# A change to a kernel

A Trainium2 kernel in raw Bass. Each change is traced through the code before it is run; then its result is given, and at the end why.

## The inputs

From the reference program:

~~~python
kernel_name = 'mk_gnn_preln_d1_gnn_r32_9c816e'
~~~

The reference program's inputs, by name, type and shape:

~~~text
x: float32 [3125, 128]
src: int32 [103125]
dst: int32 [103125]
edge_attr_16: float32 [103125, 16]
L0_gnn_W1: float32 [5, 256, 256]
L0_gnn_B1: float32 [5, 256]
L0_gnn_BNW: float32 [5, 256]
L0_gnn_BNB: float32 [5, 256]
L0_gnn_W2: float32 [5, 128, 256]
L0_gnn_B2: float32 [5, 128]
L0_gnn_EW: float32 [5, 128, 16]
L0_gnn_EB: float32 [5, 128]
~~~

## The kernel

This version passes the check below. Parts that the changes do not touch are left out, as marked.

~~~python
import concourse.bass as bass
from concourse import mybir
from contextlib import ExitStack
P = 128
N_NODES, D = 3125, 128
N_EDGES, EDGE_F = 103125, 16
HID = 2 * D
LAYERS = 5
EPS = 1e-5
NODE_TILES = -(-N_NODES // P)
LAST_ROWS = N_NODES - (NODE_TILES - 1) * P
REC = 1 + EDGE_F
GW = 3
SG = 6
SC = SG * GW
COLS = 25 * 7 * SC
STRIPS = COLS // SC
GROUPS = COLS // GW
CHUNKS = 7
CW = COLS // CHUNKS
CSTRIPS = CW // SC
WIN_G = P
WIN = 2 * P
STEP = 8
AW = NODE_TILES * GW
AP = AW + 1
SLOTS = 2
DST_SLOTS = 2
CNT_BANKS = 3
FIRSTS = -(-N_EDGES // WIN) - 1
LIN = (FIRSTS + 1) * WIN
PAIRS = LIN + WIN
FAR = 1 << 20
STRIPS0, GB = 10, 126
BLOCK0 = STRIPS0 * SG
BLOCKS = 1 + -(-(GROUPS - BLOCK0) // GB)
KEYG = BLOCK0 + (BLOCKS - 1) * GB
CHUNK_GROUPS = GROUPS // CHUNKS
OV = 2
KEYS = KEYG + OV * CHUNKS
ROW_TILES = 33
RUN = 11
TILES = ROW_TILES * NODE_TILES
STEPS = -(-(-(-N_EDGES // P)) // RUN)
DW = 40
LEAD = 6
ATTR_PARTS = ((0, 2), (2, 4), (4, 9), (9, 16), (16, 25))
DST_ROWS = (13, 12)
ORDER = -(-N_EDGES // P)
SELF_TILE = TILES
BATCH = 5
PAD_TILES = TILES + NODE_TILES
BATCHES = PAD_TILES // BATCH
UNITS = -(-NODE_TILES // 4)
UW = 4 * P
TERMS = 6
SK = TERMS * REC
PIECES = 2
# ... lines 59 to 64 stand in the diff
ACT = mybir.ActivationFunctionType
F32, BF16, FP16, I32 = mybir.dt.float32, mybir.dt.bfloat16, mybir.dt.float16, mybir.dt.int32
AX = mybir.AxisListType
W1A, W2T, B1, BNW, BNB, B2 = 0, 256, 512, 514, 516, 518
WP_COLS = 646
W1B, EWB = 0, 256
MP_COLS = 256 + SK
PLUS1, S_A, S_B, M_A, M_B, EPSC, ZERO, STACK = 0, 1, 2, 3, 4, 5, 6, 8
C_COLS = STACK + SK
ds = bass.ds
STAGE, DST_AT, TAB_AT, X_AT, ATTR_AT = 616, 1640, 1706, 1772, 2028
SUMS_AT, SQUARES_AT, SHIFT_AT, NORM_AT = 7, 20, 34, 36
PICK_AT, OV_KEYS_AT, CHECK_AT = 32, 45, 74
PAIR = 2
OV_AT = (56, 60, 74, 98, 124, 148, 170)
SPARE_ROWS, LO_AT = 6, 2250
AGG0_AT, AGG0_SPAN = 68, 106
class Steps:
    def __init__(self, engine, sem, base=0):
        self.engine, self.sem, self.base, self.n = engine, sem, base, 0
    def then(self, ins):
        self.n += 1
        ins.then_inc(self.sem, 1)
        self.engine.wait_ge(self.sem, self.base + self.n)
def in_block(b):
    return BLOCK0 if b == 0 else GB
def base_of(b):
    return 0 if b == 0 else BLOCK0 + (b - 1) * GB
def block_of(u):
    return 0 if u < STRIPS0 else 1 + (u - STRIPS0) // (GB // SG)
def starts_strip(b):
    return b + 6 if b >= 2 else -1
def keys_strip(b):
    return 2 * b + 14 if b >= 2 else 3
def strip_at(u):
    return u + sum(at <= u for at in OV_AT)
def batch_at(u):
    return u // PAIR + sum(at <= u for at in OV_AT)
def overflow_batch(c):
    return OV_AT[c] // PAIR + sum(at < OV_AT[c] for at in OV_AT)
def last_counted(n):
    for c in range(CHUNKS):
        if overflow_batch(c) == n:
            return overflow_at(c)
    return max(strip_at(u) for u in range(STRIPS) if batch_at(u) == n)
def overflow_at(c):
    return OV_AT[c] + sum(at < OV_AT[c] for at in OV_AT)
def window_of(i, q):
    return P * (i // 3) + 43 * (i % 3) + 4 * q - 17
def last_step(c):
    return max(i for i in range(STEPS) if window_of(i, 0) < (c + 1) * CW)
def step_strip(i):
    return max(i - LEAD, 0)
def ln_tiles(u, at):
    return range(2 * (u - at), min(2 * (u - at) + 2, NODE_TILES)) if at <= u else ()
def diag_pieces():
    pieces = []
    for k in range(NODE_TILES):
        a, end = k * P, min((k + 1) * P, COLS)
        while a < end:
            b = min(end, (a // CW + 1) * CW)
            pieces.append((k, a, b))
            a = b
    return pieces
def agg0_steps(u):
    n = CHUNKS * NODE_TILES - NODE_TILES
    return [(j // NODE_TILES, j % NODE_TILES) for j in range(n) if AGG0_AT + j * AGG0_SPAN // n == u]
def gin_program(nc, x, first, dst_lin, pair_lin, order, dst_win, src, dst, attr, consts, wpack, mpack, out, rest_dram, starts, picks):
    assert COLS % CHUNKS == 0 and CW % SC == 0 and CHUNKS % 2 == 1 and UNITS % 2 == 1
    assert SG * AW <= 512 and PAD_TILES % BATCH == 0 and TILES * P >= N_EDGES and STEPS * RUN <= TILES
    with ExitStack() as whole:
        def sem(name):
            return whole.enter_context(nc.semaphore(name))
        def sb(ctx, name, shape, dt):
            return ctx.enter_context(nc.sbuf_tensor(name, shape, dt))
        banks = [whole.enter_context(nc.psum_tensor(f"bank{i}", [P, 512], F32)) for i in range(8)]
        adj_t = sb(whole, "adj", [P, NODE_TILES * COLS], BF16)
        adj = adj_t[:, :].rearrange("p (k c) -> p k c", k=NODE_TILES)
        hp_t = sb(whole, "h_pieces", [P, NODE_TILES * PIECES * D], FP16)
        hp = hp_t[:, :].rearrange("p (k s f) -> p k s f", k=NODE_TILES, s=PIECES)
# ... lines 145 to 153 left out
        def half_of(s):
            return hp[UPPER * s:UPPER * s + LAST_ROWS, NODE_TILES - 1, 0, :]
# ... lines 156 to 159 left out
        def rest_view(c, w):
            return h1[:, 0, :].bitcast(BF16)[:, ds(c * (2 * LW), w)]
# ... lines 162 to 178 left out
        with ExitStack() as ctx:
# ... lines 180 to 184 left out
            iota_lo = sb(ctx, "iota_lo", [P, P], BF16)
# ... lines 186 to 211 left out
            a_oh = [carve(PAIR * SG * AP) for _ in range(SLOTS)]
            key_lo = carve(KEYS * 2).rearrange("p (g t) -> p g t", t=2)
            sums = agg0[0:REC, 0:CW]
            at = CW
            dst_oh = agg0[:, at:at + DST_SLOTS * RUN * DW].rearrange("p (b x) -> p b x", b=DST_SLOTS)
            at += DST_SLOTS * RUN * DW
            piece = agg0[0:SK, at:at + CW // 2].bitcast(BF16)
            at += CW // 2
            iota_d = agg0[:, at:at + DW]
            assert at + DW <= 4 * CW and LO_AT >= 5 * CW
# ... lines 222 to 233 left out
            ov_lo = adj[0:CHUNKS, SPARE_ROWS - 1, ATTR_AT:ATTR_AT + n_ov]
            ov_a = adj[0:CHUNKS, SPARE_ROWS - 1, ATTR_AT + n_ov:ATTR_AT + 2 * n_ov]
# ... lines 236 to 245 left out
            def lo_st(b):
                return adj[0:in_block(b), 2 * b + 1, STAGE + 4 * WIN_G:STAGE + 5 * WIN_G]
            def a_st(b):
                return adj[0:in_block(b), 2 * b + 1, STAGE + 5 * WIN_G:STAGE + 6 * WIN_G]
# ... lines 250 to 257 left out
            def squares(k):
                return adj[:, 21 + k // 8, STAGE + k % 8 * D:STAGE + (k % 8 + 1) * D]
# ... lines 260 to 279 left out
            s_iota = sem("iotas_made")
# ... lines 281 to 321 left out
            cnt_ps, att_ps, stack_ps, agg0_ps = banks[0:CNT_BANKS], banks[3:5], banks[5], banks[6:8]
            PIECES_OWN = diag_pieces()
            def out_view(u):
                return adj[:, :, ds(u * SC, SC)].rearrange("p k (g m) -> p k g m", g=SG)
# ... lines 326 to 332 left out
            def own_before(c):
                return sum(b <= (c + 1) * CW for _, _, b in PIECES_OWN)
            def agg0_products(k, c, bank, stop):
                for s in pieces_of(k):
                    last = nc.tensor.matmul(bank[:, 0:CW], hp[:, k, s, :], adj[:, k, ds(c * CW, CW)],
# ... lines 338 to 347 left out
            with nc.Block() as block:
                @block.sync
                def _(sp):
# ... lines 351 to 393 left out
                    for c in range(CHUNKS):
# ... lines 395 to 398 left out
                        sp.dma_start(adj[UPPER:UPPER + LAST_ROWS, NODE_TILES - 1, c * CW:(c + 1) * CW],
                                     adj[0:LAST_ROWS, NODE_TILES - 1, c * CW:(c + 1) * CW]).then_inc(s_copy, 16)
                    sp.wait_ge(s_copy, 16 * CHUNKS)
                @block.gpsimd
                def _(pool):
# ... lines 404 to 407 left out
                    nc.gpsimd.iota(thr[:, BLOCKS:BLOCKS + 1], [[0, 1]], base=0, channel_multiplier=CW,
# ... lines 409 to 415 left out
                    nc.gpsimd.iota(iota_lo[:, :], [[1, P]], base=0, channel_multiplier=0,
                                   allow_small_or_imprecise_dtypes=True)
                    nc.gpsimd.iota(iota_d, [[1, DW]], base=0, channel_multiplier=0,
                                   allow_small_or_imprecise_dtypes=True).then_inc(s_iota, 1)
# ... lines 420 to 438 left out
                    def low_piece(i):
                        pool.wait_ge(s_hi, i + 1)
                        nc.gpsimd.tensor_tensor(units(hp, i)[:, :, 1, :], units(x_st, i), units(hp, i)[:, :, 0, :],
                                                ALU.subtract).then_inc(hp_done, 1)
                    def add_own(n):
                        k, a, b = PIECES_OWN[n]
                        pool.wait_ge(s_ev, strip_at(-(-b // SC) - 1) + 1)
                        nc.gpsimd.tensor_tensor(adj[:, k, a:b], adj[:, k, a:b], ident[:, a - k * P:b - k * P],
                                                ALU.add).then_inc(s_own, 1)
                    def add_overflow(c):
                        if c == 0:
                            pool.wait_ge(s_pcol, 16)
                        cols = [pool.value_load(ov_col[0:1, n:n + 1], min_val=c * CW, max_val=(c + 1) * CW - GW)
# ... lines 452 to 456 left out
                        for i, col in enumerate(cols):
                            nc.gpsimd.tensor_tensor(adj[:, :, ds(col, GW)], adj[:, :, ds(col, GW)],
# ... lines 459 to 491 left out
                def _(dve):
# ... lines 493 to 551 left out
                    def one_hots(n, g, tiles):
                        if n >= SLOTS:
                            dve.wait_ge(s_cnt, last_counted(n - SLOTS) + 1)
                        equal(lo_oh[n % SLOTS][:, 0:tiles * P], iota_lo, key_lo[:, g:g + tiles], P, tiles)
# ... lines 556 to 571 left out
                    dve.wait_ge(s_iota, 1)
# ... lines 573 to 616 left out
                            dve.wait_ge(s_hi, UNITS)
                            V.tensor_tensor(half_of(1), x_st[0:LAST_ROWS, NODE_TILES - 1, :], half_of(0),
                                            ALU.subtract).then_inc(hp_done, 1)
                        if u == CHECK_AT:
                            dve.wait_ge(s_order, 32)
                            dve.wait_ge(s_step, STEPS)
                            steps.then(V.tensor_scalar(beyond, rel_d, 0.0, None, ALU.add, ALU.max, accum_out=off[:, :]))
                            steps.then(V.tensor_scalar(beyond, rel_d, 0.0, None, ALU.add, ALU.min, accum_out=at_least[:, 2:3]))
                        for h in range(2):
                            if u == CHECK_AT + 1 + h:
                                steps.then(V.tensor_tensor(moved, order_st(h)[:, 1:], order_st(h)[:, 0:ORDER // 2],
                                                           ALU.subtract))
                                steps.then(V.tensor_scalar(moved, moved, 0.0, None, ALU.add, ALU.min,
                                                           accum_out=at_least[:, h:h + 1]))
                        if u == CHECK_AT + 3:
                            steps.then(V.tensor_scalar(bad[:, 1:2], off[:, :], float(DW), None, ALU.is_ge))
                            steps.then(V.tensor_reduce(off[:, :], at_least[:, :], AX.X, ALU.min))
                            steps.then(V.tensor_scalar(bad[:, 0:1], off[:, :], 0.0, None, ALU.is_lt))
                            V.tensor_reduce(bad[:, 4:5], bad[:, 0:4], AX.X, ALU.add).then_inc(s_bad, 1)
                        if u == CHECK_AT + 8:
                            dve.wait_ge(s_all, 1)
                            V.tensor_scalar(flag[:, :], stack_ps[0:1, 0:1], 0.5, None, ALU.is_ge).then_inc(s_flag, 1)
                    dve.wait_ge(l_wp, 16)
                    w1 = wp[:, W1A:W1A + HID]
                    V.tensor_scalar(w1, w1, 1.0 / LN_SCALE, None, ALU.mult).then_inc(w1_scaled, 1)
                    dve.wait_ge(m_ps, 1)
                    edge_weight_pieces(V, steps, mt0, stack_ps)
                @block.tensor
                def _(pe):
                    def transpose_keys(bank, at, st, n):
                        return nc.tensor.matmul(bank[:, at:at + n], st, ident[0:n, 0:n], start=(at == 0), stop=True,
                                                skip_group_check=True)
                    def transposes(b):
                        pe.wait_ge(s_key, 2 * b + 2)
                        if b >= 2:
                            pe.wait_ge(s_kout, 2 * b - 2)
                        bank = agg0_ps[b % 2]
                        if b < BLOCKS:
                            transpose_keys(bank, 0, lo_st(b), in_block(b))
                            last = transpose_keys(bank, GB, a_st(b), in_block(b))
                        else:
                            for n, st in enumerate((ov_lo, ov_a)):
                                for i in range(OV):
                                    last = transpose_keys(bank, n * GB + i * CHUNKS, st[:, i * WIN_G:(i + 1) * WIN_G], CHUNKS)
                        last.then_inc(s_tr, 1)
                    def counts(n, batch, first, tiles):
                        pe.wait_ge(s_oh, batch + 1)
                        if n >= CNT_BANKS:
                            pe.wait_ge(s_ev, n - CNT_BANKS + 1)
                        lo = lo_oh[batch % SLOTS][:, first * P:(first + tiles) * P]
                        a = a_oh[batch % SLOTS][:, first * AP:(first + tiles) * AP]
                        for g in range(tiles):
                            last = nc.tensor.matmul(cnt_ps[n % CNT_BANKS][:, g * AW:(g + 1) * AW], lo[:, g * P:(g + 1) * P],
                                                    a[:, g * AP:g * AP + AW], start=(g == 0), stop=True,
                                                    skip_group_check=True)
                        last.then_inc(s_cnt, 1)
                    def attr_step(i):
                        pe.wait_ge(s_doh, i + 1)
                        k = i // 3
                        for m, (a, _) in enumerate(ATTR_PARTS):
                            if i == 3 * a:
                                pe.wait_ge(s_attr[m], 16)
                        for q in range(RUN):
                            t = (i % 3) * RUN + q
                            c0 = window_of(i, q)
                            for c in range(CHUNKS):
                                a, b = max(c0, c * CW), min(c0 + DW, (c + 1) * CW)
                                if a >= b:
                                    continue
                                opens = c not in begun
                                if opens:
                                    begun.add(c)
                                    if c >= 2:
                                        pe.wait_ge(s_sums, c - 1)
                                last = nc.tensor.matmul(att_ps[c % 2][0:REC, a - c * CW:b - c * CW],
                                                        attr_i[:, k, t * REC:(t + 1) * REC],
                                                        dst_oh[:, i % DST_SLOTS, q * DW + a - c0:q * DW + b - c0],
                                                        start=opens, stop=True, skip_group_check=True)
                        last.then_inc(s_step, 1)
                        for c in range(CHUNKS):
# ... lines 697 to 702 stand in the diff
                    for u in range(STRIPS):
                        for c in range(CHUNKS):
                            if u == OV_AT[c]:
                                counts(overflow_at(c), overflow_batch(c), 0, OV)
                        for b in range(1, BLOCKS):
                            if u == keys_strip(b) + 1:
                                transposes(b)
                        if u == OV_KEYS_AT + 1:
                            transposes(BLOCKS)
                        counts(strip_at(u), batch_at(u), u % PAIR * SG, SG)
                        if u + LEAD < STEPS:
                            attr_step(u + LEAD)
                        for c in range(CHUNKS):
                            if u == step_strip(last_step(c)) + 2:
                                pe.wait_ge(s_sums, c + 1)
                                if c >= 1:
                                    pe.wait_ge(s_s6, c)
                                stack(CW).then_inc(s_stk, 1)
                            if u == step_strip(last_step(c)) + 4:
                                pe.wait_ge(s_diag_m, 1)
                                pe.wait_ge(s_pc, 2 * c + 1)
                                take_off(diag_a, CW).then_inc(s_stk, 1)
                            if u == step_strip(last_step(c)) + 6:
                                pe.wait_ge(s_pc, 2 * c + 2)
                                take_off(diag_b, CW).then_inc(s_stk, 1)
                        if u == CHECK_AT + 6:
                            pe.wait_ge(s_bad, 1)
                            pe.wait_ge(s_s6, CHUNKS)
                            nc.tensor.matmul(stack_ps[0:1, 0:1], bad[:, 4:5], ones[:, :], start=True, stop=True,
                                             skip_group_check=True).then_inc(s_all, 1)
                        for c, k in agg0_steps(u):
                            if k == 0:
                                pe.wait_ge(s_own, own_before(c))
                                pe.wait_ge(s_ov, OV * (c + 1))
                                pe.wait_ge(hp_done, UNITS)
                                if c >= 2:
                                    pe.wait_ge(s_agg0_ev, c - 1)
                            if k == NODE_TILES - 1:
                                pe.wait_ge(s_copy, 16 * (c + 1))
                            last = agg0_products(k, c, agg0_ps[c % 2], k == NODE_TILES - 1)
                            if k == NODE_TILES - 1:
                                last.then_inc(s_agg0, 1)
                    c = CHUNKS - 1
                    pe.wait_ge(l_mp, 16)
                    pe.wait_ge(s_flag, 1)
                    edge_weight_product(pe, stack_ps).then_inc(m_ps, 1)
                    pe.wait_ge(s_own, len(PIECES_OWN))
                    pe.wait_ge(s_ov, OV * CHUNKS)
                    pe.wait_ge(s_agg0_ev, c - 1)
                    for k in range(NODE_TILES):
                        if k == NODE_TILES - 1:
# ... lines 754 to 759 stand in the diff
                        act.wait_ge(s_tr, b + 1)
                        for n, out in enumerate((key_lo, key_a)):
                            if b < BLOCKS:
                                src_ps = agg0_ps[b % 2][:, n * GB:n * GB + in_block(b)]
                                nc.scalar.activation(out[:, base_of(b):base_of(b) + in_block(b)],
                                                     src_ps.unsqueeze(2).to_broadcast([P, in_block(b), 2]),
                                                     ACT.Copy).then_inc(s_kout, 1)
                            else:
                                src_ps = agg0_ps[b % 2][:, n * GB:n * GB + OV * CHUNKS].rearrange("p (i c) -> p c i", i=OV)
                                nc.scalar.activation(out[:, KEYG:KEYG + OV * CHUNKS].rearrange("p (c i) t -> p c i t", i=OV),
                                                     src_ps.unsqueeze(3).to_broadcast([P, CHUNKS, OV, 2]),
                                                     ACT.Copy).then_inc(s_kout, 1)
                    def normalise(k):
                        nc.scalar.activation(x_st[:, k, :], x_st[:, k, :], ACT.Relu, bias=ln_shift[:, k:k + 1],
                                             scale=ln_rstd[:, k:k + 1]).then_inc(s_y, 1)
                    def high_piece(i):
                        act.wait_ge(s_y, min(4 * i + 4, NODE_TILES))
                        nc.scalar.activation(units(hp, i)[:, :, 0, :], units(x_st, i), ACT.Copy).then_inc(s_hi, 1)
                    def chunk_out(c):
                        act.wait_ge(s_agg0, c + 1)
                        if c == 5:
                            act.wait_ge(s_cnt, strip_at(STRIPS - 1) + 1)
                        nc.scalar.activation(agg0[:, c * CW:(c + 1) * CW], agg0_ps[c % 2][:, 0:CW],
                                             ACT.Copy).then_inc(s_agg0_ev, 1)
                    keys_out(0)
                    for u in range(STRIPS):
                        for c in range(CHUNKS):
                            if u == OV_AT[c]:
                                n = overflow_at(c)
                                act.wait_ge(s_cnt, n + 1)
                                if c >= 1:
                                    act.wait_ge(s_ov, OV * c)
                                nc.scalar.activation(ov_st, cnt_ps[n % CNT_BANKS][:, 0:OV * AW],
                                                     ACT.Copy).then_inc(s_ev, 1)
                        n = strip_at(u)
                        act.wait_ge(s_cnt, n + 1)
                        nc.scalar.activation(out_view(u), bank_view(n % CNT_BANKS), ACT.Copy).then_inc(s_ev, 1)
                        for b in range(1, BLOCKS):
                            if u == keys_strip(b) + 1:
                                keys_out(b)
                        if u == OV_KEYS_AT + 1:
                            keys_out(BLOCKS)
                        for c in range(CHUNKS):
                            at = u - step_strip(last_step(c))
                            if at == 1:
                                act.wait_ge(s_att, c + 1)
                                if c >= 1:
                                    act.wait_ge(s_stk, 3 * c - 2)
                                nc.scalar.activation(sums, att_ps[c % 2][0:REC, 0:CW], ACT.Copy).then_inc(s_sums, 1)
                            if at == 3:
                                if c == 0:
                                    act.wait_ge(l_c, 16)
                                act.wait_ge(s_stk, 3 * c + 1)
                                stacked_out(piece, CW).then_inc(s_pc, 1)
                            if at == 5:
                                act.wait_ge(s_stk, 3 * c + 2)
                                stacked_out(piece, CW).then_inc(s_pc, 1)
                            if at == 7:
                                act.wait_ge(s_stk, 3 * c + 3)
                                stacked_out(s6[:, c * CW:(c + 1) * CW], CW).then_inc(s_s6, 1)
                        for k in ln_tiles(u, SUMS_AT):
                            if k == 0:
                                act.wait_ge(s_x, 32)
                            nc.scalar.activation(x_st[:, k, :], x_st[:, k, :], ACT.Copy, accum_out=ln_sum[:, k:k + 1]
                                                 ).then_inc(s_sum, 1)
                            if k == NODE_TILES - 1:
                                act.wait_ge(s_sum, NODE_TILES)
                                nc.scalar.activation(ln_minus, ln_sum, ACT.Copy, scale=-1.0 / D).then_inc(s_minus, 1)
                        for k in ln_tiles(u, SQUARES_AT):
                            if k == 0:
                                act.wait_ge(s_minus, 1)
                            nc.scalar.activation(squares(k), x_st[:, k, :], ACT.Square, bias=ln_minus[:, k:k + 1],
                                                 accum_out=ln_sq[:, k:k + 1]).then_inc(s_mv, 1)
                            if k == NODE_TILES - 1:
                                act.wait_ge(s_mv, NODE_TILES)
                                nc.scalar.activation(ln_sd, ln_sq, ACT.Sqrt, bias=cst[:, EPSC:EPSC + 1], scale=1.0 / D
                                                     ).then_inc(s_sd, 1)
                        k = u - NORM_AT
                        if 0 <= k < NODE_TILES:
                            if k == 0:
# ... lines 840 to 858 left out
            g_src, g_d, g_hi = (carve(BATCH, I32) for _ in range(3))
            g_rel, g_clip = (carve(SG * BATCH, F32).rearrange("p (g j) -> p g j", g=SG) for _ in range(2))
# ... lines 861 to 882 left out
            with nc.If(general > 0):
                with nc.Block() as block:
                    @block.sync
                    def _(sp):
# ... lines 887 to 903 left out
                        sp.dma_start(adj[UPPER:UPPER + LAST_ROWS, NODE_TILES - 1, :],
                                     adj[0:LAST_ROWS, NODE_TILES - 1, :]).then_inc(s_gcopy, 16)
                        sp.wait_ge(s_gcopy, 32)
                        with sp.Fori(0, CHUNKS) as c:
                            with sp.Fori(0, NODE_TILES) as k:
                                sp.wait_ge(s_gfree, c * NODE_TILES + k + 1)
                                sp.dma_start(rest_view(0, CW), rest_dram[:, ds(k * COLS + c * CW, CW)]).then_inc(s_gload, 16)
                    @block.gpsimd
                    def _(pool):
# ... lines 913 to 917 left out
                    def _(dve):
                        V = nc.vector
                        dve.wait_ge(s_gset, 1)
                        with dve.Fori(0, STRIPS) as u:
                            with dve.Fori(0, BATCHES) as t:
# ... lines 923 to 935 left out
                                equal(g_lo, iota_lo, g_klo, P, BATCH)
# ... lines 937 to 953 left out
                    def _(pe):
                        def batch(u, t, first_batch):
# ... lines 956 to 962 left out
                            for j in range(BATCH):
                                last = nc.tensor.matmul(att_ps[0][0:REC, 0:SC], g_attr[:, j * REC:(j + 1) * REC],
# ... lines 965 to 981 left out
                        with pe.Fori(0, CHUNKS) as c:
                            for k in range(NODE_TILES):
                                agg0_products(k, c, agg0_ps[0], False)
                            for k in range(NODE_TILES):
                                pe.wait_ge(s_gload, (c * NODE_TILES + k + 1) * 16)
                                for s in pieces_of(k):
                                    last = nc.tensor.matmul(agg0_ps[0][:, 0:CW], hp[:, k, s, :], rest_view(0, CW), start=False,
# ... lines 989 to 994 left out
                    def _(act):
                        with act.Fori(0, STRIPS) as u:
                            act.wait_ge(s_gcnt, (u + 1) * BATCHES)
                            nc.scalar.activation(out_view(u), bank_view(0), ACT.Copy)
                            nc.scalar.activation(sums[:, 0:SC], att_ps[0][0:REC, 0:SC], ACT.Copy).then_inc(s_gev, 1)
# ... lines 1000 to 1005 left out
                        with act.Fori(0, CHUNKS) as c:
                            act.wait_ge(s_gagg, c + 1)
                            nc.scalar.activation(agg0[:, ds(c * CW, CW)], agg0_ps[0][:, 0:CW], ACT.Copy).then_inc(s_gagg_ev, 1)
        with ExitStack() as ctx:
            aggT = sb(ctx, "aggT", [P, LW], F32)
# ... lines 1011 to 1016 left out
            small = sb(ctx, "bn_small", [P, 22], F32)
            mv = small[:, 0:4].rearrange("p (h s) -> p h s", h=2)
            ab = small[:, 4:8]
            mean_b, sd, rstd, scale, shift, ms, ub = (small[:, a:a + 2] for a in range(8, 22, 2))
            x_res = hp_t[:, 0:2 * NODE_TILES * D].bitcast(F32).rearrange("p (k f) -> p k f", k=NODE_TILES)
            agg_ps, w2_ps = banks[0:2], banks[2:4]
            w1_ps = [banks[4:6], banks[6:8]]
            l_x = sem("residual_loaded")
            rest_loaded = sem("count_rest_loaded")
            rest_free = sem("count_rest_buffer_free")
            ones_done = sem("ones_made")
            w_chain = sem("weights_chain")
            uw_done = sem("bound_parts_done")
            bound = sem("bound_summed")
            w2_scaled = sem("w2_scaled")
            agg_done = sem("agg_done")
            agg_ev = sem("agg_evacuated")
            w1_done = sem("w1_done")
            h1_ev = sem("h1_evacuated")
            st_done = sem("bn_stats_done")
            st_last = sem("bn_stats_complete")
            mv_done = sem("bn_moments_done")
            sd_done = sem("bn_deviation_done")
            relu0_done = sem("first_unit_second_half_done")
            bn_c = sem("bn_chain")
            bn_ready = sem("bn_ready")
            relu_done = sem("relu_done")
            w2_done = sem("w2_done")
            t_done = sem("bias_added")
            hi_done = sem("high_piece_done")
            o_done = sem("out_added")
            o_st = sem("out_stored")
            BN_STEPS = 4
            WSTEPS, M_STEPS = 16, 4
            def tiles_of(u):
                return 1 if u == UNITS - 1 else 4
            def rows_of(u):
                return LAST_ROWS if u == UNITS - 1 else P
            def unit_view(half, u):
                k, r = tiles_of(u), rows_of(u)
                if u == UNITS - 1:
                    return aggT[0:r, half * D:(half + 1) * D].rearrange("p (k f) -> p k f", k=k)
                return h1[0:r, half, u * UW:u * UW + k * P].rearrange("p (k f) -> p k f", k=k)
            def w2_view(u):
                k, r = tiles_of(u), rows_of(u)
                return w2_ps[u % 2][0:r, 0:k * P].rearrange("p (k f) -> p k f", k=k)
            def hp_view(u, piece):
                k, r = tiles_of(u), rows_of(u)
                return hp[0:r, u * 4:u * 4 + k, piece, :]
            def sums_of(c):
                return aggT[:, 0:WIDTHS[c]] if c < CHUNKS - 1 else row[:, 0, 0:WIDTHS[c]]
            def later(l):
                return not (isinstance(l, int) and l == 0)
            with nc.Block() as block:
                @block.sync
                def _(sp):
                    def load_layer(l):
                        sp.wait_ge(hp_done, (l + 1) * UNITS)
                        sp.dma_start(mp, mpack[ds(l, 1)].rearrange("a p c -> (a p) c")).then_inc(l_mp, 16)
                        sp.dma_start(wp[:, :], wpack[ds(l, 1)].rearrange("a p c -> (a p) c")).then_inc(l_wp, 16)
                        with sp.If(general > 0):
                            for c, w in enumerate(WIDTHS):
                                with sp.Fori(0, NODE_TILES) as k:
                                    sp.wait_ge(rest_free, ((l - 1) * CHUNKS + c) * NODE_TILES + k + 1)
                                    sp.dma_start(rest_view(c, w), rest_dram[:, ds(k * COLS + c * LW, w)]
                                                 ).then_inc(rest_loaded, 16)
                    with sp.Fori(1, LAYERS) as l:
                        load_layer(l)
                    sp.wait_ge(agg_done, (LAYERS - 1) * CHUNKS)
                    sp.dma_start(x_res[:, 0:NODE_TILES - 1, :],
                                 x[0:(NODE_TILES - 1) * P, :].rearrange("(k p) f -> p k f", p=P)).then_inc(l_x, 16)
                    sp.dma_start(x_res[0:LAST_ROWS, NODE_TILES - 1, :],
                                 x[(NODE_TILES - 1) * P:N_NODES, :]).then_inc(l_x, 16)
                    for u in range(UNITS):
                        sp.wait_ge(o_done, u + 1)
                        if u < UNITS - 1:
                            sp.dma_start(out[u * UW:(u + 1) * UW, :].rearrange("(k p) f -> p k f", p=P),
                                         unit_view(1, u)).then_inc(o_st, 16)
                        else:
                            sp.dma_start(out[u * UW:N_NODES, :], aggT[0:LAST_ROWS, D:2 * D]).then_inc(o_st, 16)
# ... lines 1097 to 1102 stand in the diff
                            pe.wait_ge(agg_ev, n - 1)
                        def products(k, stop):
                            for s in pieces_of(k):
                                last = nc.tensor.matmul(agg_ps[b][:, 0:w], hp[:, k, s, :], adj[:, k, c * LW:c * LW + w],
                                                        start=(k == 0 and s == 0), stop=stop and s == pieces_of(k)[-1])
                            return last
                        for k in range(NODE_TILES - 1):
                            if c == 0 and k % 4 == 0:
                                pe.wait_ge(hp_done, l * UNITS + k // 4 + 1)
                            products(k, False)
                        if c == 0:
                            pe.wait_ge(hp_done, (l + 1) * UNITS)
                        with pe.If(general > 0):
                            for k in range(NODE_TILES):
                                pe.wait_ge(rest_loaded, (n * NODE_TILES + k + 1) * 16)
                                for s in pieces_of(k):
                                    last = nc.tensor.matmul(agg_ps[b][:, 0:w], hp[:, k, s, :], rest_view(c, w),
                                                            start=False, stop=False)
                                last.then_inc(rest_free, 1)
                            products(NODE_TILES - 1, True).then_inc(agg_done, 1)
                        with pe.Else():
                            products(NODE_TILES - 1, True).then_inc(agg_done, 1)
                    def hidden(l, c, b):
                        w = WIDTHS[c]
                        if c == 0:
                            pe.wait_ge(m_done, l + 1)
                            pe.wait_ge(w1_scaled, l + 1)
                        if c >= 2:
                            pe.wait_ge(h1_ev, l * CHUNKS + c - 1)
                        for h in range(2):
                            nc.tensor.matmul(w1_ps[b][h][:, 0:w], m6[:, h * P:(h + 1) * P], s6[:, c * LW:c * LW + w],
                                             start=True, stop=False)
                        if later(l):
                            pe.wait_ge(agg_ev, (l - 1) * CHUNKS + c + 1)
                        sums_in = sums_of(c) if later(l) else agg0[:, c * LW:c * LW + w]
                        for h in range(2):
                            nc.tensor.matmul(w1_ps[b][h][:, 0:w], wp[:, W1A + h * P:W1A + (h + 1) * P], sums_in,
                                             start=False, stop=True).then_inc(w1_done, 1)
                    def edge_weights(l):
                        pe.wait_ge(l_mp, (l + 1) * 16)
                        edge_weight_product(pe, w2_ps[0]).then_inc(m_ps, 1)
                    def bounds(l):
                        pe.wait_ge(uw_done, l + 1)
                        for h in range(2):
                            last = nc.tensor.matmul(w2_ps[1][:, 0:D], ones[:, :], uw[:, h * P:(h + 1) * P],
                                                    start=(h == 0), stop=(h == 1))
                        last.then_inc(bound, 1)
                    def project(l, u, final):
                        if u == 0 and not final:
                            pe.wait_ge(w2_scaled, l + 1)
                        pe.wait_ge(relu_done, l * UNITS + u + 1)
                        if u == 0:
                            pe.wait_ge(relu0_done, l + 1)
                        if u >= 2:
                            pe.wait_ge(t_done, l * UNITS + u - 1)
                        r = rows_of(u)
                        for j in range(tiles_of(u)):
                            for h in range(2):
                                a = u * UW + j * P
                                last = nc.tensor.matmul(w2_ps[u % 2][0:r, j * P:(j + 1) * P], h1[:, h, a:a + r],
                                                        wp[:, W2T + h * P:W2T + (h + 1) * P], start=(h == 0), stop=(h == 1))
                        last.then_inc(w2_done, 1)
                    def layer(l, final):
                        aggregate(l, 0, 0)
                        edge_weights(l)
                        aggregate(l, 1, 1)
                        hidden(l, 0, 0)
                        aggregate(l, 2, 0)
                        hidden(l, 1, 1)
                        if not final:
                            bounds(l)
                        for c in range(3, CHUNKS):
# ... lines 1175 to 1188 stand in the diff
                        layer(l, False)
                    layer(LAYERS - 1, True)
                @block.scalar
                def _(act):
                    def evac_agg(l, c, b, final):
                        n = (l - 1) * CHUNKS + c
                        act.wait_ge(agg_done, n + 1)
                        if 1 <= c < CHUNKS - 1:
                            act.wait_ge(w1_done, (l * CHUNKS + c) * 2)
                        if c == CHUNKS - 1 and not final:
                            act.wait_ge(w2_scaled, l + 1)
                        nc.scalar.activation(sums_of(c), agg_ps[b][:, 0:WIDTHS[c]], ACT.Copy).then_inc(agg_ev, 1)
                    def evac_h1(l, c, b):
                        for h in range(2):
                            if c == CHUNKS - 1 and h == 1:
                                act.wait_ge(st_last, l + 1)
                            else:
                                act.wait_ge(st_done, l * (2 * CHUNKS - 1) + 2 * c + h + 1)
                            last = nc.scalar.activation(h1[:, h, c * LW:c * LW + WIDTHS[c]], w1_ps[b][h][:, 0:WIDTHS[c]], ACT.Identity,
                                                        bias=wp[:, B1 + h:B1 + h + 1])
                        last.then_inc(h1_ev, 1)
                    def relu(l, u):
                        for h in range(1 if u == 0 else 2):
                            v = h1[:, h, u * UW:min((u + 1) * UW, N_NODES)]
                            last = nc.scalar.activation(v, v, ACT.Relu, bias=shift[:, h:h + 1], scale=scale[:, h:h + 1])
                        last.then_inc(relu_done, 1)
                    def normalise(l, final):
                        act.wait_ge(mv_done, l + 1)
                        nc.scalar.activation(sd[:, :], mv[:, :, 1], ACT.Sqrt, bias=cst[:, EPSC:EPSC + 1]).then_inc(sd_done, 1)
                        act.wait_ge(bn_ready, l + 1)
                        for u in range(UNITS + 2):
                            if u < UNITS:
                                relu(l, u)
                            if u >= 2 and not final:
                                act.wait_ge(t_done, l * UNITS + u - 1)
                                nc.scalar.activation(hp_view(u - 2, 0), unit_view(0, u - 2), ACT.Relu).then_inc(hi_done, 1)
                    def layer(l, final):
                        act.wait_ge(l_wp, (l + 1) * 16)
                        evac_agg(l, 0, 0, final)
                        for c in range(1, CHUNKS):
                            evac_agg(l, c, c % 2, final)
                            evac_h1(l, c - 1, (c - 1) % 2)
                        evac_h1(l, CHUNKS - 1, 0)
                        normalise(l, final)
                    for c in range(CHUNKS):
                        evac_h1(0, c, c % 2)
                    normalise(0, False)
                    for l in range(1, LAYERS - 1):
                        layer(l, False)
                    layer(LAYERS - 1, True)
                @block.gpsimd
                def _(pool):
                    nc.gpsimd.memset(ones[:, :], 1.0).then_inc(ones_done, 1)
                @block.vector
                def _(dve):
                    V = nc.vector
                    def absolute(out, v):
                        return V.scalar_tensor_tensor(out, v, -1.0, v, ALU.mult, ALU.max)
                    def weights(l, final):
                        steps = Steps(dve, w_chain, l * WSTEPS)
                        dve.wait_ge(l_wp, (l + 1) * 16)
                        w1 = wp[:, W1A:W1A + HID]
                        w2 = wp[:, W2T:W2T + HID].rearrange("p (h f) -> p h f", h=2)
                        if later(l):
                            V.tensor_scalar(w1, w1, inv[:, 0:1], None, ALU.mult).then_inc(w1_scaled, 1)
                            dve.wait_ge(m_ps, l + 1)
                            edge_weight_pieces(V, steps, mt, w2_ps[0])
                        else:
                            dve.sem_inc(w_chain, M_STEPS)
                            steps.n = M_STEPS
                        if final:
                            return steps
                        steps.then(absolute(ab, wp[:, BNW:BNB + 2]))
                        steps.then(V.scalar_tensor_tensor(ub, ab[:, 0:2], float(N_NODES) ** 0.5, ab[:, 2:4], ALU.mult,
                                                          ALU.add))
                        parts = uw[:, :].rearrange("p (h f) -> p h f", h=2)
                        steps.then(absolute(parts, w2))
                        V.tensor_tensor(parts, parts, ub.unsqueeze(2).to_broadcast([P, 2, D]), ALU.mult).then_inc(uw_done, 1)
                        return steps
                    def scale_of_bound(l, steps):
# ... lines 1269 to 1412 left out
~~~

## The check

Each version is built for the chip and then run in the instruction-level simulator with its race detector on. The run must end, and the outputs must be finite and agree with the reference within bounds. A version can fail by a data race, a semaphore race, a deadlock, NaN or inf, wrong values, a read of memory that it has not written, or a refusal by the build. The simulator fills memory that was never written with NaN and refuses most reads of bytes that still belong to an earlier tile.

## Change 1, to the kernel above

~~~diff
--- before.py
+++ after.py
@@ -59,6 +59,7 @@
 UPPER = 64
 LW = 504
 WIDTHS = [min(LW, N_NODES - c * LW) for c in range(CHUNKS)]
+WARM_START, WARM_TAIL, WARM_FLAG, WARM_NORM = 45, 4, 4, 15
 LN_SCALE = 1024.0
 TOP = 2.0 ** 14
 ALU = mybir.AluOpType
@@ -697,6 +698,9 @@
                             if i == last_step(c):
                                 pe.sem_inc(s_att, 1)
                     begun = set()
+                    pe.wait_ge(s_iota, 1)
+                    for n in range(WARM_START):
+                        nc.tensor.matmul(agg0_ps[1][:, 0:P], iota_lo[:, :], iota_lo[:, :], start=True, stop=True)
                     for i in range(LEAD):
                         attr_step(i)
                     transposes(0)
@@ -754,6 +758,8 @@
                             pe.wait_ge(s_copy, 16 * CHUNKS)
                         last = agg0_products(k, c, agg0_ps[c % 2], k == NODE_TILES - 1)
                     last.then_inc(s_agg0, 1)
+                    for n in range(WARM_TAIL):
+                        nc.tensor.matmul(att_ps[1][:, 0:CW], hp[:, 0, 0, :], adj[:, 0, 0:CW], start=True, stop=True)
                 @block.scalar
                 def _(act):
                     def keys_out(b):
@@ -1097,6 +1103,9 @@
                     sp.wait_ge(o_st, 16 * UNITS)
                 @block.tensor
                 def _(pe):
+                    def keep_busy(n):
+                        for _ in range(n):
+                            nc.tensor.matmul(agg_ps[1][:, 0:LW], hp[:, 0, 0, :], adj[:, 0, 0:LW], start=True, stop=True)
                     def aggregate(l, c, b):
                         n, w = (l - 1) * CHUNKS + c, WIDTHS[c]
                         if c >= 2:
@@ -1175,14 +1184,17 @@
                             aggregate(l, c, c % 2)
                             hidden(l, c - 1, (c - 1) % 2)
                         hidden(l, CHUNKS - 1, 0)
+                        keep_busy(WARM_NORM)
                         for u in range(UNITS):
                             project(l, u, final)
                     pe.wait_ge(ones_done, 1)
                     pe.sem_inc(rest_free, 1)
+                    keep_busy(WARM_FLAG)
                     for c in range(CHUNKS):
                         hidden(0, c, c % 2)
                         if c == 1:
                             bounds(0)
+                    keep_busy(WARM_NORM)
                     for u in range(UNITS):
                         project(0, u, False)
                     for l in range(1, LAYERS - 1):
~~~

### Trace

1. The hunks, in order.
- Hunk 1: four new constants, `WARM_START, WARM_TAIL, WARM_FLAG, WARM_NORM = 45, 4, 4, 15`.
- Hunk 2: PE gains a wait on `s_iota` and 45 matmuls. They read `iota_lo` and write `agg0_ps[1]` (bank 7), columns 0:128.
- Hunk 3: four matmuls at the end of the first PE body. They read `hp[:, 0, 0, :]` and `adj[:, 0, 0:CW]` and write `att_ps[1]` (bank 4).
- Hunk 4: `keep_busy(n)`, reading `hp[:, 0, 0, :]` and `adj[:, 0, 0:LW]` and writing `agg_ps[1]` (bank 1).
- Hunk 5: calls to it: 15 in every `layer`, 4 before layer 0's hidden products, 15 after them.

2. Shapes and operands. CW = 3150/7 = 450, so 1800 bytes; LW = 504, so 2016 bytes; both fit a 2 KiB bank. The stationary operand is 128 by 128. The pair of FP16 `hp` and BF16 `adj` is the one `agg0_products` multiplies; `iota_lo` is BF16 on both sides. The outputs are F32 PSUM. All legal.

3. Warm start: who writes `iota_lo`? Pool issues `nc.gpsimd.iota(iota_lo[:, :], ...)` and then the `iota_d` one with `.then_inc(s_iota, 1)`. Each core passes through its share of the first before the second, and the Trainium skill's GPSIMD page says an instruction completes only when all eight cores are done. So `pe.wait_ge(s_iota, 1)` covers `iota_lo`. Bank 7 is next written by `transposes(1)`, on PE itself, and ACT reads it only after `s_tr`. This closes.

4. Warm tail: is bank 4 still being read? Odd chunks use it, chunk 5 last. ACT's copy to `sums` increments `s_sums`, and PE's stack code runs `pe.wait_ge(s_sums, c + 1)`, up to 7, before the tail. `adj[:, 0, 0:450]` and `hp` are complete after `pe.wait_ge(s_own, ...)`, `s_ov` and `hp_done`. The next printed user of bank 4 in the ordinary path is `w1_ps[0][0]`, written by PE later. Clean.

5. `keep_busy(WARM_FLAG)` on bank 1, formerly `cnt_ps[1]`: ACT's last evacuations raise `s_ev`, `add_own` waits on them, and PE has waited on `s_own` for all pieces. Layer 0 uses no `agg_ps`. The 15 after layer 0's hidden products meet the same empty bank.

6. `keep_busy(WARM_NORM)` inside `layer(l)`: could ACT still be reading bank 1? Chunk 5 is its last aggregate there, and `evac_agg(l, 5, 1)` reads it. `hidden(l, 5, 1)` waits `agg_ev >= (l - 1) * 7 + 6`, and `hidden(l, 6, 0)` waits for +7, both before `keep_busy`. The bank is free.

7. Could `hp[:, 0, 0, :]` be rewritten during those reads? In layers 0 to 3 ACT writes `hp_view(0, 0)` at u = 2 after `t_done >= l * UNITS + 1`. The name and the `t_done` bank reuse put that after project 0, which PE issues after `keep_busy`; matmuls complete in program order. Not a problem in the non-final layers.

8. The final layer, l = 4, has another writer. `x_res = hp_t[:, 0:2 * NODE_TILES * D].bitcast(F32)` covers all of `hp_t`: `x_res[:, 0, :]` is bytes 0:512 of each partition, and `hp[:, 0, 0, :]` is bytes 0:256. SP runs `sp.wait_ge(agg_done, (LAYERS - 1) * CHUNKS)`, that is 28, then `sp.dma_start(x_res[:, 0:NODE_TILES - 1, :], ...)`. Is anything else held before that DMA? `load_layer(4)` needs `hp_done >= 125 / 25 * 7 = 35`, already met when layer 4 aggregates. The 28th `agg_done` comes from `aggregate(4, 6, 0)`.

9. After that increment PE issues `hidden(4, 5, 1)`, `hidden(4, 6, 0)` and then `keep_busy(15)`, since `layer` calls it without testing `final`. Those 15 matmuls read bytes 0:256 of `hp_t` while SP's DMA may be writing them. Does a semaphore order them? Before that DMA SP waits on nothing raised after `keep_busy`, and PE never waits on `l_x` in the printed body before it. In the old code the `products(NODE_TILES - 1, True)` that raises `agg_done` was the last reader of `hp`, which is why 28 sufficed. The new reads fall outside that guard.

10. Bank 1's result is thrown away, so an output would not show the damage, but the SBUF access is an unordered DMA write against PE read on every schedule. The start, tail, flag and non-final calls raised no fault. The forecast is a data race on `hp` tile 0 between the residual load and the last layer's `keep_busy`.

Verdict before the run: it fails with a data race (chance of passing: 4 in 100).

### Result

The version failed with a data race.

~~~text
RaceCondition: Single-core race (core 0)
READ(h_pieces) without proper synchronization with prior op WRITE(h_pieces) that updates residual_loaded to 16, but this READ only waited on residual_loaded >= 0. The prior op is SDMA packets on HWDGE queue of SP (qSPDynamicHW) engines 0,1,2,3,4,5,6,7,8,9,10,11,12,13,14,15 (#42 on engine 0).
Prior Instruction I-5743 :  SP DMACopy wait:S[agg_done]>=28 out=[dt.float32@h_pieces_set:[[3200, 128], [128, 24], [1, 128]]] in=[dt.float32@x_set:[[512, 32], [16384, 24], [1, 512]]] queue=qSPDynamicHW mode=Copy oob_is_err=True cce_op=AluOpType.bypass single_packet=False dst_dge_shape=(262144, 4, 512, 24, 1048576, 32, 0, 1) ant_dge_precooked=False  update:S[residual_loaded]+=16
Current Instruction I-9939 :  PE Matmult out=[dt.float32@bank1_set:[[512, 128], [1, 504]]] in=[dt.bfloat16@adj_set:[[78750, 128], [1, 504]], dt.float16@h_pieces_set:[[6400, 128], [1, 128]]] start_tensor_calc=True stop_tensor_calc=True tile_size=(128, 128) tile_position=(0, 0) 
~~~

## Trying a fix

Steps 8 and 9 found it: I-5743 is the `x_res` load released at `agg_done` 28, and I-9939 is the final `keep_busy` reading `h_pieces` with `residual_loaded` waited only to 0. The filler needs a stationary operand outside `hp_t`; `adj` keeps the final filler too.

~~~diff
--- before.py
+++ after.py
@@ -1106,5 +1106,5 @@
                     def keep_busy(n):
                         for _ in range(n):
-                            nc.tensor.matmul(agg_ps[1][:, 0:LW], hp[:, 0, 0, :], adj[:, 0, 0:LW], start=True, stop=True)
+                            nc.tensor.matmul(agg_ps[1][:, 0:LW], adj[:, 0, 0:P], adj[:, 0, 0:LW], start=True, stop=True)
                     def aggregate(l, c, b):
                         n, w = (l - 1) * CHUNKS + c, WIDTHS[c]
~~~

Every `keep_busy` call now reads only `adj`, which the residual load never writes, so the old release at 28 is again behind the last `hp` reader. `adj[:, 0, 0:P]` is a written 128 by 128 BF16 block, and no count changes. The remaining risk is a left-out line that reuses `adj` as scratch after the last aggregation, or a second fault that the race hid; neither seems likely. Chance of passing: 90 in 100.

The patched version passed the check.

The pass confirms that moving the stationary operand off `hp_t` is enough in the simulator; the patched version was not run on a chip. The patch cures the fault: the unordered read is gone, with no wait added and every filler matmul kept. Moving the operand is one choice, not a need: SP could instead wait for a count that PE raises after the last `keep_busy` (not run). It gives up only the FP16 by BF16 operand pair in `keep_busy`. The `WARM_TAIL` loop still reads `hp` and needs no mending. No run tested a hunk alone, so none is proven by itself.

## Why change 1 failed

The deciding rule is that a wait on a semaphore count puts a later write only behind the reads that are themselves ordered before the increments that the wait counts; any other read needs an ordering of its own. It comes from the code's semaphores and the message. Before the change, the `products(NODE_TILES - 1, True)` call that raises the last `agg_done` was the last reader of `hp`, so SP's wait covered every read.

On a chip the reads could see mixed bytes, but the products land in bank 1, which no printed line reads afterwards in that layer. No output would change by the printed code (not run; some Vector lines are left out).

The trace in hindsight. Steps 8 and 9 decided it. Recounted: (5 - 1) * 7 = 28; `n` = 3 * 7 + 6 = 27, so `aggregate(4, 6, 0)` raises the 28th; 128 F32 values are 512 bytes, 128 FP16 are 256.

The 35 of step 8 is `(l + 1) * UNITS`, that is 5 * 7, in the code. Step 7 rests on left-out lines: where `t_done` is raised is not printed, and the step leans on its name. The patched version settles for the simulator that the warm start, the bank reuse and the tail's read of `hp` in step 4 are clean. Its `keep_busy` no longer reads `hp`, so it does not test the reads that step 7 clears. The trace named no second fault, and the patched version's run showed none.

To carry over. When dummy matmuls are added after the last real use of a buffer, look for a later alias of their operands and for the semaphore count that releases it. That count was placed for the old last reader, and a discarded result does not exempt the read from the race check.
